# A change to a kernel

A Trainium2 kernel in Tile for eight cores. Each change is traced through the code before it is run; then its result is given, and at the end why.

## The reference

~~~python
import numpy as np
import jax
import jax.numpy as jnp
def _softmax(x, axis=-1):
    return jax.nn.softmax(x, axis=axis)
def _gelu(x):
    return jax.nn.gelu(x, approximate=True)
def _silu(x):
    return jax.nn.silu(x)
def _sigmoid(x):
    return jax.nn.sigmoid(x)
def _layernorm(x, axis=-1, eps=1e-05):
    m = jnp.mean(x, axis=axis, keepdims=True)
    v = jnp.var(x, axis=axis, keepdims=True)
    return (x - m) / jnp.sqrt(v + eps)
def _scatter_add(tgt, idx, src, axis=0):
    return tgt.at[idx].add(src)
def _segment_sum(src, seg, n):
    return jax.ops.segment_sum(src, seg, n)
kernel_name = 'mk_seq_postln_d1_jaxref_r8_63142f'
def setup_float32(seed: int=0):
    np.random.seed(seed)
    _w = jnp.asarray
    def _L0_attn_setup():
        import jax, jax.numpy as jnp
        import numpy as np
        import math
        N_HEAD = 16
        N_EMBD = 128
        HEAD_D = N_EMBD // N_HEAD
        BASE = 1250
        def rope(Y):
            d = Y.shape[-1]
            t = Y.shape[-2]
            theta = BASE ** (-2.0 * jnp.arange(d // 2, dtype=Y.dtype) / d)
            theta2 = jnp.concatenate([theta, theta], axis=0)
            pos = jnp.arange(1, t + 1, dtype=Y.dtype)
            C = pos[:, None] * theta2[None, :]
            cos, sin = (jnp.cos(C), jnp.sin(C))
            Y2 = jnp.concatenate([-Y[..., d // 2:], Y[..., :d // 2]], axis=-1)
            return Y * cos + Y2 * sin
        key = jax.random.key(0)
        ks = jax.random.split(key, 9)
        s = 0.02
        x = jax.random.normal(ks[0], (4, 256, N_EMBD), dtype=jnp.float32)
        Wq = jax.random.normal(ks[1], (N_EMBD, N_EMBD), dtype=jnp.float32) * s
        bq = jnp.zeros((N_EMBD,), dtype=jnp.float32)
        Wk = jax.random.normal(ks[2], (N_EMBD, N_EMBD), dtype=jnp.float32) * s
        bk = jnp.zeros((N_EMBD,), dtype=jnp.float32)
        Wv = jax.random.normal(ks[3], (N_EMBD, N_EMBD), dtype=jnp.float32) * s
        bv = jnp.zeros((N_EMBD,), dtype=jnp.float32)
        Wo = jax.random.normal(ks[4], (N_EMBD, N_EMBD), dtype=jnp.float32) * s
        bo = jnp.zeros((N_EMBD,), dtype=jnp.float32)
        return {'x': x, 'Wq': Wq, 'bq': bq, 'Wk': Wk, 'bk': bk, 'Wv': Wv, 'bv': bv, 'Wo': Wo, 'bo': bo}
    _L0_attn_in = _L0_attn_setup()
    def _L0_ffn_setup():
        import jax, jax.numpy as jnp
        import numpy as np
        key = jax.random.key(0)
        k1, k2, k3 = jax.random.split(key, 3)
        B, S, D, E, H = (4, 256, 128, 8, 128)
        x = jax.random.normal(k1, (B, S, D), dtype=jnp.float32)
        Wg = jax.random.normal(k2, (D, E), dtype=jnp.float32) / np.sqrt(D)
        We = jax.random.normal(k3, (E, D, H), dtype=jnp.float32) / np.sqrt(D)
        be = jnp.zeros((E, H), dtype=jnp.float32)
        return {'x': x, 'Wg': Wg, 'We': We, 'be': be}
    _L0_ffn_in = _L0_ffn_setup()
    _d = {'L0_attn_x': _L0_attn_in['x'], 'L0_attn_Wq': _L0_attn_in['Wq'], 'L0_attn_bq': _L0_attn_in['bq'], 'L0_attn_Wk': _L0_attn_in['Wk'], 'L0_attn_bk': _L0_attn_in['bk'], 'L0_attn_Wv': _L0_attn_in['Wv'], 'L0_attn_bv': _L0_attn_in['bv'], 'L0_attn_Wo': _L0_attn_in['Wo'], 'L0_attn_bo': _L0_attn_in['bo'], 'L0_ffn_Wg': _L0_ffn_in['Wg'], 'L0_ffn_We': _L0_ffn_in['We'], 'L0_ffn_be': _L0_ffn_in['be']}
    _x0 = _d['L0_attn_x']
    _d['L0_attn_x'] = jax.random.normal(jax.random.fold_in(jax.random.key(0), 1), (16, 512, 128), dtype=_x0.dtype)
    del _x0
    return _d
def reference_float32(L0_attn_x, L0_attn_Wq, L0_attn_bq, L0_attn_Wk, L0_attn_bk, L0_attn_Wv, L0_attn_bv, L0_attn_Wo, L0_attn_bo, L0_ffn_Wg, L0_ffn_We, L0_ffn_be):
    def _L0_attn_ref(x, Wq, bq, Wk, bk, Wv, bv, Wo, bo):
        import jax, jax.numpy as jnp
        import numpy as np
        import math
        N_HEAD = 16
        N_EMBD = 128
        HEAD_D = N_EMBD // N_HEAD
        BASE = 1250
        def rope(Y):
            d = Y.shape[-1]
            t = Y.shape[-2]
            theta = BASE ** (-2.0 * jnp.arange(d // 2, dtype=Y.dtype) / d)
            theta2 = jnp.concatenate([theta, theta], axis=0)
            pos = jnp.arange(1, t + 1, dtype=Y.dtype)
            C = pos[:, None] * theta2[None, :]
            cos, sin = (jnp.cos(C), jnp.sin(C))
            Y2 = jnp.concatenate([-Y[..., d // 2:], Y[..., :d // 2]], axis=-1)
            return Y * cos + Y2 * sin
        b, t, _ = x.shape
        def split_heads(y):
            return y.reshape(b, t, N_HEAD, HEAD_D).transpose(0, 2, 1, 3)
        q = split_heads(x @ Wq.T + bq)
        k = split_heads(x @ Wk.T + bk)
        v = split_heads(x @ Wv.T + bv)
        q, k = (rope(q), rope(k))
        scale = math.sqrt(HEAD_D)
        att = jnp.einsum('bhqd,bhkd->bhqk', q, k) / scale
        mask = jnp.tril(jnp.ones((t, t), dtype=bool))
        att = jnp.where(mask, att, -jnp.inf)
        att = jax.nn.softmax(att, axis=-1)
        y = jnp.einsum('bhqk,bhkd->bhqd', att, v)
        y = y.transpose(0, 2, 1, 3).reshape(b, t, N_EMBD)
        return y @ Wo.T + bo
    def _L0_ffn_ref(x, Wg, We, be):
        import jax, jax.numpy as jnp
        import numpy as np
        B, S, D = x.shape
        E = Wg.shape[1]
        T = B * S
        xf = x.reshape(T, D)
        gates = jax.nn.softmax(xf @ Wg, axis=-1)
        top_g, top_i = jax.lax.top_k(gates, 2)
        top_g = top_g / jnp.sum(top_g, axis=-1, keepdims=True)
        tok = jnp.arange(T)
        dispatch = jnp.zeros((E, T), dtype=gates.dtype)
        for i in range(2):
            dispatch = dispatch.at[top_i[:, i], tok].add(top_g[:, i])
        y = jnp.einsum('td,edh->eth', xf, We) + be[:, None, :]
        out = jnp.einsum('et,eth->th', dispatch, y)
        return out.reshape(B, S, -1)
    x = L0_attn_x
    x = _layernorm(x + _L0_attn_ref(x, L0_attn_Wq, L0_attn_bq, L0_attn_Wk, L0_attn_bk, L0_attn_Wv, L0_attn_bv, L0_attn_Wo, L0_attn_bo), axis=-1)
    x = _layernorm(x + _L0_ffn_ref(x, L0_ffn_Wg, L0_ffn_We, L0_ffn_be), axis=-1)
    return x
_drawn_inputs = setup_float32
def setup_float32(seed=0):
    import zlib
    import numpy as np
    out = dict(_drawn_inputs(seed))
    spreads = {'L0_attn_bq': (0.0, 0.8),
     'L0_attn_bk': (0.0, 0.8),
     'L0_attn_bv': (0.0, 0.1),
     'L0_attn_bo': (0.0, 0.1),
     'L0_ffn_be': (0.0, 0.1)}
    factors = {'L0_attn_Wq': 8.0, 'L0_attn_Wk': 5.692}
    for name, (base, spread) in spreads.items():
        noise = np.random.default_rng([zlib.crc32(name.encode()), seed]).standard_normal(out[name].shape)
        drawn = base * np.exp(spread * noise) if base else spread * noise
        out[name] = jnp.asarray(drawn.astype(out[name].dtype))
    for name, factor in factors.items():
        out[name] = (out[name] * factor).astype(out[name].dtype)
    return out
def setup_inputs():
    return {k: jnp.asarray(v).astype(jnp.bfloat16) for k, v in setup_float32(0).items()}
def reference(**inputs):
    out = reference_float32(**{k: v.astype(jnp.float32) for k, v in inputs.items()})
    return jax.tree.map(lambda v: v.astype(jnp.bfloat16), out)
~~~

## The kernel

This version passes the check below. Parts that the changes do not touch are left out, as marked.

~~~python
import numpy as np
import ml_dtypes
from collections import deque
from contextlib import ExitStack
import concourse.bass as bass
from concourse import mybir
BF = mybir.dt.bfloat16
F32 = mybir.dt.float32
AF = mybir.ActivationFunctionType
OP = mybir.AluOpType
AX = mybir.AxisListType
ET = mybir.EngineType
bf16 = ml_dtypes.bfloat16
def input_shard_spec():
    return {"L0_attn_x": (("core_a", "core_b", "hbm"), None, None)}
def _consts():
    c = {}
    I = np.eye(128, dtype=np.float32)
    R = np.zeros((128, 128), np.float32)
    for h in range(16):
        for d in range(8):
            if d < 4:
                R[h * 8 + d + 4, h * 8 + d] = -1.0
            else:
                R[h * 8 + d - 4, h * 8 + d] = 1.0
    C = I - 1.0 / 128
    row0 = np.zeros((128, 128), np.float32)
    row0[0] = 1.0
    c["mats"] = np.concatenate([I, R], 1).astype(bf16)
    c["mats2"] = np.concatenate([C, np.zeros((128, 16)), row0], 1).astype(bf16)
    theta = 1250.0 ** (-2.0 * np.arange(4) / 8)
    pos = np.arange(1, 513)
    ang = theta[:, None].astype(np.float32) * pos[None, :].astype(np.float32)
    cos = np.tile(np.cos(ang), (32, 1))
    sin = np.tile(np.sin(ang), (32, 1))
    s = 1 / np.sqrt(8.0)
    cs = np.stack([cos * s, sin * s, cos, sin], 1).astype(bf16)
    c["cs"] = np.stack([cs[:, :, :256], cs[:, :, 256:]], 0)
    km = np.zeros((128, 8), np.float32)
    for p in range(128):
        km[p, p % 64 // 8] = 1
    c["km"] = km
    return c
def kernel(tc, ins, outs):
    nc = tc.nc
    K = _consts()
    x, out = ins["L0_attn_x"], outs[0]
    d_mats = nc.inline_tensor(K["mats"], name="c_mats")
    d_mats2 = nc.inline_tensor(K["mats2"], name="c_mats2")
    d_cs = nc.inline_tensor(K["cs"], name="c_cs")
    d_km = nc.inline_tensor(K["km"], name="c_km")
    W = {k: ins["L0_attn_" + k] for k in ("Wq", "Wk", "Wv", "Wo", "bq", "bk", "bv", "bo")}
    with ExitStack() as es:
        cp = es.enter_context(tc.sbuf_pool(name="const", bufs=1))
# ... lines 55 to 57 left out
        M_BUFS = {"m": 2, "l": 1, "s": 2}
        LO, HI = 1e-30, 1e30
        U = [(0, 0, (0, 1)), (0, 1, (0, 1)), (1, 0, (0, 1)), (1, 1, (0,)), (1, 1, (1,))]
# ... lines 61 to 64 left out
        mats = cp.tile([128, 256], BF, name="mats")
        ident, rotm = mats[:, 0:128], mats[:, 128:256]
        M = cp.tile([128, 272], BF, name="M")
        cen, row0 = M[:, 0:128], M[:, 144:272]
        xsA = cp.tile([128, 4, 2, 128], BF, name="xsA")
        xs = [xsA[:, u] for u in range(4)]
        w_sb = {k: cp.tile([128, 128], BF, name="w" + k) for k in ("Wq", "Wk", "Wv", "Wo")}
        cs = [cp.tile([128, 4, 256], BF, name=f"cs{i}") for i in range(2)]
        km = cp.tile([128, 8], F32, name="km")
        we = cp.tile([128, 8, 128], BF, name="we")
        bcol = {k: cp.tile([128, 1], BF, name="c" + k) for k in ("bq", "bk", "bv", "bo")}
        beS = cp.tile([128, 2, 128], BF, name="beS")
        def ldx(eng, u):
            eng.dma_start(out=xs[u], in_=x[u // 2, (u % 2) * 256:(u % 2) * 256 + 256].rearrange("(t p) d -> p t d", p=128))
        def ldb(eng, k):
            eng.dma_start(out=bcol[k][:], in_=W[k].rearrange("(p o) -> p o", o=1))
        nc.sync.dma_start(out=mats[:], in_=d_mats[:, :])
        nc.scalar.dma_start(out=w_sb["Wq"][:], in_=W["Wq"][:, :])
        ldx(nc.sync, 0)
        nc.scalar.dma_start(out=w_sb["Wk"][:], in_=W["Wk"][:, :])
        ldb(nc.sync, "bq")
        ldb(nc.scalar, "bk")
        nc.scalar.preload_act_table_set("natural_log_exp_and_others")
        nc.sync.dma_start(out=cs[0][:], in_=d_cs[0])
        nc.sync.dma_start(out=km[:], in_=d_km[:, :])
        nc.sync.dma_start(out=w_sb["Wv"][:], in_=W["Wv"][:, :])
        ldx(nc.sync, 1)
        nc.sync.dma_start(out=cs[1][:], in_=d_cs[1])
        ldx(nc.sync, 2)
        ldx(nc.sync, 3)
        nc.sync.dma_start(out=M[:], in_=d_mats2[:, :])
        nc.sync.dma_start(out=M[:, 128:136], in_=ins["L0_ffn_Wg"][:, :])
        nc.sync.dma_start(out=w_sb["Wo"][:], in_=W["Wo"][:, :])
        ldb(nc.sync, "bv")
        ldb(nc.sync, "bo")
        xall = cp.tile([128, 8, 1024], BF, name="xall")
        rsA = cp.tile([128, 8, 16], F32, name="rsA")
        fl = cp.tile([128, 8], F32, name="fl")
        flall = cp.tile([128, 8, 8], F32, name="flall")
        nc.gpsimd.memzero(fl[:])
        va = [cp.tile([128, 2, 16, 9], BF, name=f"va{u}") for u in range(4)]
        kM = [cp.tile([128, 8, 256], BF, name=f"kM{u}") for u in range(4)]
        epsc = cp.tile([128, 2], F32, name="epsc")
        onesm = cp.tile([128, 512], BF, name="onesm")
        nc.vector.memset(onesm[:], 1.0)
        nc.vector.memset(epsc[:, 0:1], 1e-5)
        nc.vector.memset(epsc[:, 1:2], 1e-10)
        nc.gpsimd.memset(va[0][:], 1.0)
        nc.gpsimd.memzero(kM[2][:])
        nc.gpsimd.memset(va[2][:], 1.0)
        nc.gpsimd.memset(va[1][:], 1.0)
        nc.gpsimd.memset(va[3][:], 1.0)
        nc.gpsimd.dma_start(out=we[:], in_=ins["L0_ffn_We"].rearrange("e d h -> d e h"))
        nc.gpsimd.memzero(beS[:])
        for i in range(2):
            nc.gpsimd.dma_start(out=beS[8 * i:8 * i + 8, i, :], in_=ins["L0_ffn_be"][:, :])
        dr = es.enter_context(tc.tile_pool(name="dram", bufs=1, space=bass.MemoryType.DRAM))
        kc = dr.tile([128, 256], BF, name="kc")
        kd = dr.tile([128, 2048], BF, name="kd")
        nc.sync.dma_start(out=kd[:], in_=kM[2][:].rearrange("p h c -> p (h c)"))
        kd_diag = [bass.AP(kd[:].tensor, kd[:].offset + g * 64 * 2048, [[8 * 2048 + 256, 8], [2048, 8], [1, 256]]) for g in range(2)]
        d_disp = [dr.tile([16, 128], BF, name=f"d_disp{i}") for i in range(3)]
        dispB = [cp.tile([128, 16, 128], BF, name=f"dispB{i}") for i in range(3)]
        dpad = [cp.tile([128, 128], BF, name=f"dpad{i}") for i in range(5)]
        for t in dpad:
            nc.gpsimd.memzero(t[:])
        brow = cp.tile([128, 144], BF, name="brow")
        nc.gpsimd.memzero(brow[:])
        wqT = cp.tile([128, 256], BF, name="wqT")
        wkT = cp.tile([128, 256], BF, name="wkT")
        wvT = cp.tile([128, 128], BF, name="wvT")
        woM = cp.tile([128, 144], BF, name="woM")
        brot = cp.tile([128, 2], F32, name="brot")
        bres = cp.tile([128, 1], F32, name="bres")
        xT = [cp.tile([128, 256], BF, name=f"xT{u}") for u in range(4)]
        qT = [cp.tile([128, 256], BF, name=f"qT{u}") for u in range(4)]
        oT = [cp.tile([128, 256], BF, name=f"oT{i}") for i in range(4)]
        res = [cp.tile([128, 2, 128], BF, name=f"res{i}") for i in range(4)]
        every = [cp.tile([128, 8, 256], BF, name=f"every{i}") for i in range(4)]
        def mk(u, slots, kb):
            b, H, qts = U[u]
            qs = [q for q in qts if 2 * H + q >= kb]
            w = 128 * len(qs)
            n = 512 // w
            return [(u, [(8 * f + r, kb, 512 * f + i * w, w) for i, r in enumerate(slots[g:g + n]) for f in range(2)])
                    for g in range(0, len(slots), n)]
        lo, hi = list(range(4)), list(range(4, 8))
        S = []
        for u, hd, kbs in ((0, lo, (0, 1)), (0, hi, (0, 1)), (1, lo, (0, 1)), (2, lo, (0, 1)), (2, hi, (0, 1)),
                           (1, hi, (0, 1)), (1, lo, (2, 3)), (1, hi, (2, 3)),
                           (3, lo, (2, 0, 1)), (3, hi, (2, 0, 1)), (4, lo, (3, 0, 1, 2)), (4, hi, (3, 0, 1, 2))):
            for kb in kbs:
                S += mk(u, hd, kb)
        clk = {"PE": 1.7, "ACT": 0.0, "DVE": 3.0, "SP": 0.0, "Pool": 0.0}
        exps = [0]
        LAT = 0.22
        def free_act(t):
            return exps[0] >= len(S) and max(t, clk["ACT"]) + 1.0 < max(t, clk["DVE"]) + 0.6
        m_live = {"m": [], "l": [], "s": []}
        late = []
        have = {('q', 0), ('k', 0)}
        def mt(shape, dt=F32, nm="m", tag="m"):
            if exps[0] >= len(S) and use_s(tag):
                tag = "s"
            lv = m_live[tag]
            n = M_BUFS[tag]
            assert len(lv) < n or not lv[-n]
            lv.append(True)
            if tag == "s":
                return (tag, len(lv) - 1), ps_s.tile(shape, dt, name=nm, tag="sc")
            return (tag, len(lv) - 1), (ps_m if tag == "m" else ps_l).tile(shape, dt, name=nm, tag=tag)
        m_time = {}
        def tag_time(tag, cnt=1):
            t = 0.0
            lv = m_live[tag]
            for i in range(cnt):
                j = len(lv) + i - M_BUFS[tag]
                if j >= 0:
                    if lv[j]:
                        return None
                    t = max(t, m_time.get((tag, j), 0.0))
            return t
        def use_s(tag):
            a, b = tag_time(tag), tag_time("s")
            return a is None or (b is not None and b < a)
        def mfree(ix):
            m_live[ix[0]][ix[1]] = False
        def wprep(k, dst, n, act, tag="m"):
            ix, p = mt([128, 512], tag=tag)
            nc.tensor.matmul(p[:, :n], w_sb[k][:], mats[:, :n], start=True, stop=True)
            if act:
                nc.scalar.copy(dst[:], p[:, :n])
            else:
                nc.vector.tensor_copy(out=dst[:], in_=p[:, :n])
            mfree(ix)
# ... lines 200 to 224 left out
        def xpose_pe(w):
            ix, p = mt([128, 2, 128], BF, "mt")
            for i in range(2):
                nc.tensor.transpose(p[:, i], xs[w][:, i], ident)
            return ix, p
        def xpose_dve(w, ixp):
            ix, p = ixp
            nc.vector.tensor_copy(out=xT[w][:], in_=p[:].rearrange("a b c -> a (b c)"))
            mfree(ix)
        def rope_mm(w, src):
            ix, p = mt([128, 2, 256])
            for r in range(2):
                nc.tensor.matmul(p[:, r], src[:, r * 128:(r + 1) * 128], xT[w][:], start=True, stop=True)
            return ix, p
        def rope_dve(w, ixp, dst, bk, bi, ci):
            ix, p = ixp
            t = wk.tile([128, 2, 256], BF, name="ropet")
            for r in range(2):
                bias = bcol[bk][:] if r == 0 else brot[:, bi:bi + 1]
                nc.vector.scalar_tensor_tensor(t[:, r], p[:, r], bias, cs[w % 2][:, ci + r], op0=OP.add, op1=OP.mult)
            nc.vector.tensor_add(dst, t[:, 0], t[:, 1])
            mfree(ix)
        kk = [cp.tile([128, 256], BF, name=f"kk{w}") for w in range(4)]
        def mask(w, r):
            nc.vector.tensor_scalar(kM[w][:, r], kk[w][:], km[:, r:r + 1], None, op0=OP.mult)
        def masks(w):
            if w in (1, 3):
                clk["SP"] = max(clk["SP"], clk["DVE"]) + 5.5
                nc.sync.dma_start(out=kc[:], in_=kk[w][:])
                for g in range(2):
                    nc.sync.dma_start(out=kd_diag[g], in_=kc[64 * g:64 * g + 64, :].rearrange("(h j) c -> h j c", j=8))
                nc.sync.dma_start(out=kM[w][:], in_=kd[:].rearrange("p (h c) -> p h c", c=256))
                return
            for r in range(4):
                mask(w, r)
            for h in (4, 12, 5, 13, 6, 14, 7, 15):
                clk["SP"] = max(clk["SP"], clk["DVE"]) + 0.56
                nc.sync.dma_start(out=kM[w][8 * h:8 * h + 8, h % 8], in_=kk[w][8 * h:8 * h + 8, :])
        def v_pe(w):
            ix, p = mt([128, 2, 128])
            for kb in range(2):
                nc.tensor.matmul(p[:, kb], xT[w][:, kb * 128:(kb + 1) * 128], wvT[:], start=True, stop=True)
            return ix, p
        def v_dve(w, ixp):
            ix, p = ixp
            nc.vector.tensor_copy(out=va[w][:, :, :, 0:8], in_=p[:].rearrange("p k (h d) -> p k h d", d=8))
            mfree(ix)
        def proj_x(w):
            yield "PE", 0.14, 1
            a = xpose_pe(w)
            yield "DVE", 0.2, 0
            xpose_dve(w, a)
        def proj_q(w):
            yield "PE", 0.27, 1
            pq = rope_mm(w, wqT)
            yield "DVE", 1.1, 0
            rope_dve(w, pq, qT[w][:], "bq", 0, 0)
            have.add(("q", w))
        def proj_k(w):
            yield "PE", 0.27, 1
            pk = rope_mm(w, wkT)
            yield "DVE", 1.1 + (0.8 if w == 2 else 0), 0
            rope_dve(w, pk, kk[w][:], "bk", 1, 2)
            masks(w)
            have.add(("k", w))
        def proj_v(w):
            yield "PE", 0.14, 1
            a = v_pe(w)
            yield "DVE", 0.33, 0
            v_dve(w, a)
        def proj(w):
            yield from proj_x(w)
            if w == 1:
                yield from proj_q(w)
            else:
                yield from proj_k(w)
                yield from proj_q(w)
                yield from proj_v(w)
        def proj_kv(w):
            yield from proj_k(w)
            yield from proj_v(w)
        def guard():
            mm = cp.tile([128, 2], F32, name="gmm")
# ... lines 308 to 319 left out
            flm = cp.tile([128, 1], BF, name="flm")
# ... lines 321 to 327 left out
        fli = cp.tile([1, 1], mybir.dt.int32, name="fli")
        def post(u, tail=False):
# ... lines 330 to 339 left out
            on = wk.tile([128, 2, 16, 8], BF, name="on")[:, :nt]
# ... lines 341 to 361 left out
        def ffn(xTu, oTu, nt, dp, rs_t, tail=False, j=None):
            B = [128, nt, 8]
            xv = xTu.rearrange("d (p i) -> d i p", i=nt)
            ov = oTu.rearrange("d (p i) -> d i p", i=nt)
            def centre():
                ix, p = mt([128, 512])
                nc.tensor.matmul(p[:, :128 * nt], cen, xv, start=True, stop=False)
                nc.tensor.matmul(p[:, :128 * nt], woM[:, 0:128], ov, start=False, stop=True)
                return ix, p
# ... lines 371 to 381 left out
            lg = sm.tile([128, 2, 8], F32, name="lg")[:, :nt]
            st = sm.tile([128, 2, 6], F32, name="st")[:, :nt]
            mv = sm.tile([128, 2, 2], F32, name="mv")[:, :nt]
# ... lines 385 to 391 left out
            top = sm.tile([128, 2, 8], F32, name="top")[:, :nt]
            for i in range(nt):
                nc.vector.max(top[:, i], lg[:, i])
            e = sm.tile([128, 2, 8], F32, name="e")[:, :nt]
# ... lines 396 to 398 left out
            lnv = sm.tile([128, 2], F32, name="lnv")[:, :nt]
            rstd = sm.tile([128, 2], F32, name="rstd")[:, :nt]
            std = sm.tile([128, 2], F32, name="std")[:, :nt]
            nc.scalar.activation(lnv, mv[:, :, 1], AF.Ln, bias=epsc[:, 0:1])
            nc.scalar.activation(rstd, lnv, AF.Exp, scale=-0.5)
            ee = sm.tile([128, 2, 8], F32, name="ee")[:, :nt]
# ... lines 405 to 413 left out
            rcT = wk.tile([128, 256], BF, name="rcT")
# ... lines 415 to 419 left out
            def we_mm():
                i, eh = blocks.pop(0)
                ix, p = mt([128, 4, 128], tag="s" if tail else "m")
                nc.tensor.matmul(p[:], rcv[:, i], we[:, eh * 4:eh * 4 + 4], start=True, stop=True)
                pend.append((ix, p, i, eh))
# ... lines 425 to 429 left out
            em = sm.tile([128, 2, 8], F32, name="em")[:, :nt]
            den = sm.tile([128, 2], F32, name="den")[:, :nt]
# ... lines 432 to 434 left out
            rden = sm.tile([128, 2], F32, name="rden")[:, :nt]
            nc.vector.reciprocal(rden, den)
            boosts.clear() if j is None else boosts.pop(3 + j, None)
            dT = sm.tile([128, 128], BF, name="dT")
# ... lines 439 to 442 left out
            else:
                disp = sm.tile([128, 2, 8], F32, name="disp")[:, :nt]
            nc.vector.tensor_tensor(disp, em, rden.unsqueeze(2).to_broadcast(B), op=OP.mult)
            nc.vector.tensor_tensor(dp[:, 0:8 * nt].rearrange("p (a b) -> p a b", b=8), disp, std.unsqueeze(2).to_broadcast(B), op=OP.mult)
            if j is not None:
# ... lines 448 to 457 left out
                prod = wk.tile([128, 2, 8, 128], BF, name="prod")
# ... lines 459 to 474 left out
            prod = wk.tile([128, 2, 8, 128], BF, name="prod")
# ... lines 476 to 516 left out
        def ffn_end(nt, ix, acc, mv, rs_t):
            yield "DVE", 0.35 + 0.28 * nt, 0
            st2 = sm.tile([128, 2, 6], F32, name="st2")[:, :nt]
            mv2 = sm.tile([128, 2, 2], F32, name="mv2")[:, :nt]
# ... lines 521 to 524 left out
            vv = sm.tile([128, 2], F32, name="vv")[:, :nt]
            nc.vector.scalar_tensor_tensor(vv, mv[:, :, 1], 1e-5, mv2[:, :, 1], op0=OP.mult, op1=OP.add)
            early = exps[0] < len(S) - 3
            if early:
                cc2 = wk.tile([128, 2, 128], F32, name="cc2")[:, :nt]
# ... lines 530 to 535 left out
            rstd2 = sm.tile([128, 2], F32, name="rstd2")[:, :nt]
            nc.scalar.activation(rstd2, vv, AF.Exp, scale=-0.5)
            yield "DVE", (0.2 if early else 0.32) * nt, 0
            for i in range(nt):
                if early:
                    nc.vector.tensor_scalar(rs_t[:, i], cc2[:, i], rstd2[:, i:i + 1], None, op0=OP.mult)
                else:
                    nc.vector.tensor_scalar(rs_t[:, i], acc[:, i], mv2[:, i, 0:1], rstd2[:, i:i + 1], op0=OP.subtract, op1=OP.mult)
            if not early:
                mfree(ix)
        pts = {}
        blk = {}
        po_t = {}
        done_g = set()
        cnt_u = {u: 16 * len(U[u][2]) for u in range(len(U))}
        def emit_scores(n):
            u, s = S[n]
            b, H, qts = U[u]
            sc = ps_s.tile([128, 1024], F32, name="sc")
            q1 = (qts[-1] + 1) * 128
            for h, kb, c0, w in s:
                half = slice(64 * (h // 8), 64 * (h // 8) + 64)
                nc.tensor.matmul(sc[:, c0:c0 + w], kM[b * 2 + kb // 2][half, h % 8, (kb % 2) * 128:(kb % 2) * 128 + 128],
                                 qT[b * 2 + H][half, q1 - w:q1], start=True, stop=True)
            return sc
        def emit_exp(n, sc):
            u, s = S[n]
            b, H, qts = U[u]
            pt = pp.tile([128, 1024], BF, name="pt")
            nc.scalar.activation(pt[:], sc[:], AF.Exp)
            pts[n] = pt
            kb, w = s[0][1], s[0][3]
            q0 = qts[-1] + 1 - w // 128
            for h, _, c0, _ in s:
                for j in range(w // 128):
                    blk[(u, q0 + j, h, kb)] = (n, c0 + 128 * j)
            if 2 * H + q0 == kb:
                v = pt[:].rearrange("p (c x) -> p c x", x=w)[:, :, 0:128]
                nc.gpsimd.affine_select(out=v, in_=v, pattern=[[0, 1024 // w], [1, 128]], compare_op=OP.is_ge,
                                        fill=0.0, base=0, channel_multiplier=-1)
            out_g = []
            for h, _, _, _ in s:
                for q in qts:
                    if (u, q, h) not in done_g and all((u, q, h, k) in blk for k in range(2 * H + q + 1)):
                        done_g.add((u, q, h))
                        out_g.append((u, q, h))
            return out_g
        def emit_pv(g, pe_end):
            u, q, h = g
            b, H, qts = U[u]
            if u not in po_t:
                po_t[u] = ps_o.tile([128, len(qts), 16, 9], F32, name="po")
# ... lines 588 to 598 left out
        po_free = []
        o_done = []
        gens = []
        def add_gen(g, prio, ready, late_gate=False):
            gens.append([prio, ready, next(g), g])
        with tc.manual_schedule(engines={ET.PE, ET.Activation, ET.DVE, ET.SP}):
# ... lines 605 to 613 left out
            nc.tensor.matmul(p[:, 0:1], rotm, bcol["bq"][:], start=True, stop=True)
            nc.tensor.matmul(p[:, 1:2], rotm, bcol["bk"][:], start=True, stop=True)
            nc.vector.tensor_copy(out=brot[:], in_=p[:, :2])
            mfree(ix)
            iq, pq = rope_mm(0, wqT)
            pk = rope_mm(0, wkT)
            ix, p = mt([128, 512], tag="l")
# ... lines 621 to 623 left out
            tq = wk.tile([128, 2, 256], BF, name="tq")
            for r in range(2):
                bias = bcol["bq"][:] if r == 0 else brot[:, 0:1]
                nc.scalar.activation(tq[:, r], pq[:, r], AF.Identity, bias=bias)
            mfree(iq)
            rope_dve(0, pk, kk[0][:], "bk", 1, 2)
            nc.vector.tensor_tensor(tq[:], tq[:], cs[0][:, 0:2], op=OP.mult)
            nc.vector.tensor_add(qT[0][:], tq[:, 0], tq[:, 1])
            for r in (0, 1):
                mask(0, r)
            scs = {0: emit_scores(0)}
            for r in (2, 3):
                mask(0, r)
            wprep("Wv", wvT, 128, False)
            scs[1] = emit_scores(1)
            v_dve(0, v_pe(0))
            for r in range(4, 8):
                mask(0, r)
            N = len(S)
            sc_done = {0: 0.0, 1: 0.6}
            exp_end = {}
            nexp, nsc = 0, 2
            pvq = deque()
# ... lines 647 to 652 left out
            def slot_time(k):
                t = 0.0
                for tag, cnt in (k if isinstance(k, dict) else {"m": k}).items():
                    a = tag_time(tag, cnt)
                    if nexp >= N:
                        b = tag_time("s", cnt)
                        a = b if a is None else a if b is None else min(a, b)
                    if a is None:
                        return None
                    t = max(t, a)
                return t
            while nexp < N or pvq or gens or pending:
                for p_ in list(pending):
                    if p_[0] <= max(clk["ACT"], clk["DVE"]):
                        pending.remove(p_)
                        add_gen(p_[2], p_[1], p_[0])
                if not gens and not pvq and nexp >= N and pending:
                    p_ = pending.pop(0)
                    add_gen(p_[2], p_[1], p_[0])
                cand = []
                sc_t = None
                if nsc < N:
                    u, st_ = S[nsc]
                    need = {("q", U[u][0] * 2 + U[u][1])} | {("k", U[u][0] * 2 + e[1] // 2) for e in st_}
                    if need <= have and nsc - 2 in exp_end:
                        sc_t = max(clk["PE"], exp_end[nsc - 2] + LAT)
                        cand.append((sc_t, exp_end[nsc - 2] - 0.5, "sc", None))
                if nexp < N and nexp in sc_done:
                    cand.append((max(clk["ACT"], sc_done[nexp] + LAT), 2, "exp", None))
                if pvq:
                    g = pvq[0]
                    if g[0] in po_t or not po_t or len(po_free) == len(po_t):
                        t = max(clk["PE"], pv_ready[g] + LAT, po_time + LAT if g[0] not in po_t else 0.0)
                        if True:
                            cand.append((t, pv_ready[g], "pv", None))
                last = None
                for i, (prio, ready, req, g) in sorted(enumerate(gens), key=lambda e: e[1][0] != 1):
                    eng, dur, k = req[:3]
                    if len(req) > 3 and not req[3]:
                        continue
                    if len(req) > 4:
                        ready = max(ready, req[4])
                    t = max(clk[eng], ready)
                    if k:
                        ts = slot_time(k)
                        if ts is None:
                            continue
                        t = max(t, ts + LAT)
                    if prio == 1:
                        last = (eng, t)
                    elif last and last[0] == eng and t < last[1] < t + dur - 0.1:
                        continue
                    if eng == "PE" and sc_t is not None and t + dur > sc_t + 0.25 and t < ready + 0.8:
                        continue
                    boost = 3.0 * (prio <= 1) + boosts.get(prio, 0.0) + 2.0 * (holder[0] is g and m_live["l"][-1])
                    cand.append((t, ready - boost if eng != "ACT" else -1.0, "gen", i))
                if not cand and pending:
                    p_ = pending.pop(0)
                    add_gen(p_[2], p_[1], p_[0])
                    continue
                assert cand, (nsc, nexp, [(g_[0], g_[2]) for g_ in gens], pvq, po_free, list(po_t), have)
                t, _, kind, i = min(cand, key=lambda c: (round(c[0], 2), c[1]))
                if kind == "sc":
                    scs[nsc] = emit_scores(nsc)
                    clk["PE"] = t + 0.3
                    sc_done[nsc] = clk["PE"]
                    nsc += 1
                elif kind == "exp":
# ... lines 721 to 723 left out
                    u, st_ = S[nexp]
                    kb, w = st_[0][1], st_[0][3]
                    rdy = clk["ACT"]
                    if 2 * U[u][1] + U[u][2][-1] + 1 - w // 128 == kb:
                        clk["Pool"] = max(clk["Pool"], rdy + LAT) + (1.03 if w == 128 else 0.58)
                        rdy = clk["Pool"]
                    for g in new:
                        pvq.append(g)
                        pv_ready[g] = max([rdy] + [pv_ready.get(("b",) + (g[0], g[1], g[2]), 0.0)])
                    for h, _, _, _ in st_:
                        for q in U[u][2]:
# ... lines 735 to 742 left out
                else:
                    prio, ready, req, g = gens[i]
                    eng, dur = req[:2]
                    if eng == "PE" and len(po_free) == len(U):
                        if junk[0] is None:
                            junk[0] = ps_o.tile([128, 512], F32, name="po")
# ... lines 749 to 767 left out
        with tc.If(safe < 128):
# ... lines 769 to 772 left out
            with tc.For_i(0, 16, 1) as bi:
                xb = cp.tile([128, 4, 128], BF, name="s_x")
                nc.sync.dma_start(out=xb[:], in_=xall[:].rearrange("p r (c f) -> p (r c) f", c=2)[:, bass.ds(bi, 1), :].rearrange("p o (t d) -> p (o t) d", d=128))
                xTb = cp.tile([128, 512], BF, name="s_xT")
                qb = cp.tile([128, 512], BF, name="s_q")
                kb_ = cp.tile([128, 512], BF, name="s_k")
                vb = cp.tile([128, 4, 128], BF, name="s_v")
                ob = cp.tile([128, 4, 128], BF, name="s_o")
                oTb = cp.tile([128, 512], BF, name="s_oT")
                kh = cp.tile([128, 512], BF, name="s_kh")
                sb = cp.tile([128, 512], F32, name="s_s")
                pb = cp.tile([128, 512], BF, name="s_p")
                pT = cp.tile([128, 128], BF, name="s_pT")
                tr = cp.tile([128, 2, 256], BF, name="s_t")
                sdp = cp.tile([128, 128], BF, name="s_dp")
                mx = cp.tile([128, 1], F32, name="s_mx")
                sm_ = cp.tile([128, 1], F32, name="s_sm")
                rs_t = [cp.tile([128, 2, 128], BF, name=f"s_r{i}") for i in range(2)]
# ... lines 791 to 796 left out
                for hf in range(2):
                    cols = slice(hf * 256, hf * 256 + 256)
                    for src, dst, bk, bi_, ci in ((wqT, qb, "bq", 0, 0), (wkT, kb_, "bk", 1, 2)):
                        ix, p = mt([128, 2, 256])
                        for r in range(2):
                            nc.tensor.matmul(p[:, r], src[:, r * 128:(r + 1) * 128], xTb[:, cols], start=True, stop=True)
                            bias = bcol[bk][:] if r == 0 else brot[:, bi_:bi_ + 1]
                            nc.vector.scalar_tensor_tensor(tr[:, r], p[:, r], bias, cs[hf][:, ci + r], op0=OP.add, op1=OP.mult)
                        nc.vector.tensor_add(dst[:, cols], tr[:, 0], tr[:, 1])
                        mfree(ix)
                for t in range(4):
                    ix, p = mt([128, 128])
                    nc.tensor.matmul(p[:], xTb[:, t * 128:(t + 1) * 128], wvT[:], start=True, stop=True)
                    nc.vector.tensor_copy(out=vb[:, t], in_=p[:])
                    mfree(ix)
                for h in range(16):
                    nc.vector.tensor_scalar(kh[:], kb_[:], km[:, h % 8:h % 8 + 1], None, op0=OP.mult)
                    half = slice(64 * (h // 8), 64 * (h // 8) + 64)
                    for qt in range(4):
                        n = (qt + 1) * 128
                        ix, p = mt([128, 512])
                        nc.tensor.matmul(p[:, :n], qb[half, qt * 128:n], kh[half, :n], start=True, stop=True)
                        nc.vector.tensor_copy(out=sb[:, :n], in_=p[:, :n])
                        mfree(ix)
                        nc.gpsimd.affine_select(out=sb[:, qt * 128:n], in_=sb[:, qt * 128:n], pattern=[[-1, 128]], compare_op=OP.is_ge,
                                                fill=-1e30, base=0, channel_multiplier=1)
                        nc.vector.reduce_max(mx[:], sb[:, :n], axis=AX.X)
                        nc.vector.tensor_scalar(mx[:], mx[:], -1.0, None, op0=OP.mult)
                        nc.scalar.activation(pb[:, :n], sb[:, :n], AF.Exp, bias=mx[:], accum_out=sm_[:])
                        nc.vector.reciprocal(sm_[:], sm_[:])
                        po_s = ps_o.tile([128, 8], F32, name="po")
                        for t in range(qt + 1):
                            ix, p = mt([128, 128], BF, "mt")
                            nc.tensor.transpose(p[:], pb[:, t * 128:(t + 1) * 128], ident)
                            nc.vector.tensor_copy(out=pT[:], in_=p[:])
                            mfree(ix)
                            nc.tensor.matmul(po_s[:], pT[:], vb[:, t, 8 * h:8 * h + 8], start=(t == 0), stop=(t == qt))
                        nc.vector.tensor_scalar(ob[:, qt, 8 * h:8 * h + 8], po_s[:], sm_[:], None, op0=OP.mult)
                for t in range(4):
# ... lines 836 to 845 left out
~~~

## The check

Each version is built for the chip and then run in the instruction-level simulator with its race detector on. The run must end, and the outputs must be finite and agree with the reference within bounds. A version can fail by a data race, a semaphore race, a deadlock, NaN or inf, wrong values, a read of memory that it has not written, or a refusal by the build. The simulator fills memory that was never written with NaN and refuses most reads of bytes that still belong to an earlier tile. Tile gives a tile its slot at its first write; tiles of one tag take their slots in the order in which the code first writes them, while other ready work may be reordered; a deadlock over slots is found when the kernel is built.

## Change 1, to the kernel above

~~~diff
--- before.py
+++ after.py
@@ -36,9 +36,9 @@
     s = 1 / np.sqrt(8.0)
     cs = np.stack([cos * s, sin * s, cos, sin], 1).astype(bf16)
     c["cs"] = np.stack([cs[:, :, :256], cs[:, :, 256:]], 0)
-    km = np.zeros((128, 8), np.float32)
+    km = np.zeros((128, 4), np.float32)
     for p in range(128):
-        km[p, p % 64 // 8] = 1
+        km[p, p % 32 // 8] = 1
     c["km"] = km
     return c
 def kernel(tc, ins, outs):
@@ -70,7 +70,7 @@
         xs = [xsA[:, u] for u in range(4)]
         w_sb = {k: cp.tile([128, 128], BF, name="w" + k) for k in ("Wq", "Wk", "Wv", "Wo")}
         cs = [cp.tile([128, 4, 256], BF, name=f"cs{i}") for i in range(2)]
-        km = cp.tile([128, 8], F32, name="km")
+        km = cp.tile([128, 4], F32, name="km")
         we = cp.tile([128, 8, 128], BF, name="we")
         bcol = {k: cp.tile([128, 1], BF, name="c" + k) for k in ("bq", "bk", "bv", "bo")}
         beS = cp.tile([128, 2, 128], BF, name="beS")
@@ -103,33 +103,34 @@
         flall = cp.tile([128, 8, 8], F32, name="flall")
         nc.gpsimd.memzero(fl[:])
         va = [cp.tile([128, 2, 16, 9], BF, name=f"va{u}") for u in range(4)]
-        kM = [cp.tile([128, 8, 256], BF, name=f"kM{u}") for u in range(4)]
+        kM = [cp.tile([128, 4, 256], BF, name=f"kM{u}") for u in range(4)]
+        qM = [cp.tile([128, 4, 256], BF, name=f"qM{u}") for u in range(4)]
         epsc = cp.tile([128, 2], F32, name="epsc")
         onesm = cp.tile([128, 512], BF, name="onesm")
         nc.vector.memset(onesm[:], 1.0)
         nc.vector.memset(epsc[:, 0:1], 1e-5)
         nc.vector.memset(epsc[:, 1:2], 1e-10)
+        nc.gpsimd.memzero(qM[0][:])
         nc.gpsimd.memset(va[0][:], 1.0)
-        nc.gpsimd.memzero(kM[2][:])
-        nc.gpsimd.memset(va[2][:], 1.0)
-        nc.gpsimd.memset(va[1][:], 1.0)
-        nc.gpsimd.memset(va[3][:], 1.0)
-        nc.gpsimd.dma_start(out=we[:], in_=ins["L0_ffn_We"].rearrange("e d h -> d e h"))
-        nc.gpsimd.memzero(beS[:])
-        for i in range(2):
-            nc.gpsimd.dma_start(out=beS[8 * i:8 * i + 8, i, :], in_=ins["L0_ffn_be"][:, :])
         dr = es.enter_context(tc.tile_pool(name="dram", bufs=1, space=bass.MemoryType.DRAM))
-        kc = dr.tile([128, 256], BF, name="kc")
-        kd = dr.tile([128, 2048], BF, name="kd")
-        nc.sync.dma_start(out=kd[:], in_=kM[2][:].rearrange("p h c -> p (h c)"))
-        kd_diag = [bass.AP(kd[:].tensor, kd[:].offset + g * 64 * 2048, [[8 * 2048 + 256, 8], [2048, 8], [1, 256]]) for g in range(2)]
         d_disp = [dr.tile([16, 128], BF, name=f"d_disp{i}") for i in range(3)]
         dispB = [cp.tile([128, 16, 128], BF, name=f"dispB{i}") for i in range(3)]
         dpad = [cp.tile([128, 128], BF, name=f"dpad{i}") for i in range(5)]
-        for t in dpad:
-            nc.gpsimd.memzero(t[:])
         brow = cp.tile([128, 144], BF, name="brow")
-        nc.gpsimd.memzero(brow[:])
+        def pool_setup():
+            nc.gpsimd.memzero(qM[2][:])
+            nc.gpsimd.memzero(qM[1][:])
+            nc.gpsimd.memset(va[2][:], 1.0)
+            nc.gpsimd.memset(va[1][:], 1.0)
+            nc.gpsimd.dma_start(out=we[:], in_=ins["L0_ffn_We"].rearrange("e d h -> d e h"))
+            nc.gpsimd.memzero(brow[:])
+            nc.gpsimd.memzero(beS[:])
+            for i in range(2):
+                nc.gpsimd.dma_start(out=beS[8 * i:8 * i + 8, i, :], in_=ins["L0_ffn_be"][:, :])
+            nc.gpsimd.memzero(qM[3][:])
+            nc.gpsimd.memset(va[3][:], 1.0)
+            for t in dpad:
+                nc.gpsimd.memzero(t[:])
         wqT = cp.tile([128, 256], BF, name="wqT")
         wkT = cp.tile([128, 256], BF, name="wkT")
         wvT = cp.tile([128, 128], BF, name="wvT")
@@ -137,7 +138,6 @@
         brot = cp.tile([128, 2], F32, name="brot")
         bres = cp.tile([128, 1], F32, name="bres")
         xT = [cp.tile([128, 256], BF, name=f"xT{u}") for u in range(4)]
-        qT = [cp.tile([128, 256], BF, name=f"qT{u}") for u in range(4)]
         oT = [cp.tile([128, 256], BF, name=f"oT{i}") for i in range(4)]
         res = [cp.tile([128, 2, 128], BF, name=f"res{i}") for i in range(4)]
         every = [cp.tile([128, 8, 256], BF, name=f"every{i}") for i in range(4)]
@@ -145,10 +145,10 @@
             b, H, qts = U[u]
             qs = [q for q in qts if 2 * H + q >= kb]
             w = 128 * len(qs)
-            n = 512 // w
-            return [(u, [(8 * f + r, kb, 512 * f + i * w, w) for i, r in enumerate(slots[g:g + n]) for f in range(2)])
-                    for g in range(0, len(slots), n)]
-        lo, hi = list(range(4)), list(range(4, 8))
+            n = 256 // w
+            return [(u, [(4 * g + r, kb, (4 * i + g) * w, w) for i, r in enumerate(slots[f:f + n]) for g in range(4)])
+                    for f in range(0, len(slots), n)]
+        lo, hi = [0, 1], [2, 3]
         S = []
         for u, hd, kbs in ((0, lo, (0, 1)), (0, hi, (0, 1)), (1, lo, (0, 1)), (2, lo, (0, 1)), (2, hi, (0, 1)),
                            (1, hi, (0, 1)), (1, lo, (2, 3)), (1, hi, (2, 3)),
@@ -162,7 +162,7 @@
             return exps[0] >= len(S) and max(t, clk["ACT"]) + 1.0 < max(t, clk["DVE"]) + 0.6
         m_live = {"m": [], "l": [], "s": []}
         late = []
-        have = {('q', 0), ('k', 0)}
+        have = {('q', 0), ('k', 0), ('v', 0)}
         def mt(shape, dt=F32, nm="m", tag="m"):
             if exps[0] >= len(S) and use_s(tag):
                 tag = "s"
@@ -236,30 +236,24 @@
             for r in range(2):
                 nc.tensor.matmul(p[:, r], src[:, r * 128:(r + 1) * 128], xT[w][:], start=True, stop=True)
             return ix, p
+        def split_q(w, a, b_):
+            for g in range(4):
+                rows = slice(32 * g, 32 * g + 32)
+                (nc.gpsimd if w == 0 and g >= 2 else nc.vector).tensor_add(qM[w][rows, g], a[rows], b_[rows])
         def rope_dve(w, ixp, dst, bk, bi, ci):
             ix, p = ixp
             t = wk.tile([128, 2, 256], BF, name="ropet")
             for r in range(2):
                 bias = bcol[bk][:] if r == 0 else brot[:, bi:bi + 1]
                 nc.vector.scalar_tensor_tensor(t[:, r], p[:, r], bias, cs[w % 2][:, ci + r], op0=OP.add, op1=OP.mult)
-            nc.vector.tensor_add(dst, t[:, 0], t[:, 1])
+            if dst is None:
+                split_q(w, t[:, 0], t[:, 1])
+            else:
+                nc.vector.tensor_add(dst, t[:, 0], t[:, 1])
             mfree(ix)
         kk = [cp.tile([128, 256], BF, name=f"kk{w}") for w in range(4)]
         def mask(w, r):
             nc.vector.tensor_scalar(kM[w][:, r], kk[w][:], km[:, r:r + 1], None, op0=OP.mult)
-        def masks(w):
-            if w in (1, 3):
-                clk["SP"] = max(clk["SP"], clk["DVE"]) + 5.5
-                nc.sync.dma_start(out=kc[:], in_=kk[w][:])
-                for g in range(2):
-                    nc.sync.dma_start(out=kd_diag[g], in_=kc[64 * g:64 * g + 64, :].rearrange("(h j) c -> h j c", j=8))
-                nc.sync.dma_start(out=kM[w][:], in_=kd[:].rearrange("p (h c) -> p h c", c=256))
-                return
-            for r in range(4):
-                mask(w, r)
-            for h in (4, 12, 5, 13, 6, 14, 7, 15):
-                clk["SP"] = max(clk["SP"], clk["DVE"]) + 0.56
-                nc.sync.dma_start(out=kM[w][8 * h:8 * h + 8, h % 8], in_=kk[w][8 * h:8 * h + 8, :])
         def v_pe(w):
             ix, p = mt([128, 2, 128])
             for kb in range(2):
@@ -277,21 +271,25 @@
         def proj_q(w):
             yield "PE", 0.27, 1
             pq = rope_mm(w, wqT)
-            yield "DVE", 1.1, 0
-            rope_dve(w, pq, qT[w][:], "bq", 0, 0)
+            yield "DVE", 1.7, 0
+            rope_dve(w, pq, None, "bq", 0, 0)
             have.add(("q", w))
         def proj_k(w):
             yield "PE", 0.27, 1
             pk = rope_mm(w, wkT)
-            yield "DVE", 1.1 + (0.8 if w == 2 else 0), 0
+            yield "DVE", 1.1, 0
             rope_dve(w, pk, kk[w][:], "bk", 1, 2)
-            masks(w)
+            for h in (0, 2):
+                yield "DVE", 0.4, 0
+                mask(w, h)
+                mask(w, h + 1)
             have.add(("k", w))
         def proj_v(w):
             yield "PE", 0.14, 1
             a = v_pe(w)
             yield "DVE", 0.33, 0
             v_dve(w, a)
+            have.add(("v", w))
         def proj(w):
             yield from proj_x(w)
             if w == 1:
@@ -553,10 +551,11 @@
             b, H, qts = U[u]
             sc = ps_s.tile([128, 1024], F32, name="sc")
             q1 = (qts[-1] + 1) * 128
-            for h, kb, c0, w in s:
-                half = slice(64 * (h // 8), 64 * (h // 8) + 64)
-                nc.tensor.matmul(sc[:, c0:c0 + w], kM[b * 2 + kb // 2][half, h % 8, (kb % 2) * 128:(kb % 2) * 128 + 128],
-                                 qT[b * 2 + H][half, q1 - w:q1], start=True, stop=True)
+            n = 512 // s[0][3]
+            for j in range(0, len(s), n):
+                h, kb, c0, w = s[j]
+                nc.tensor.matmul(sc[:, c0:c0 + 512], kM[b * 2 + kb // 2][:, h % 4, (kb % 2) * 128:(kb % 2) * 128 + 128],
+                                 qM[b * 2 + H][:, h // 4:h // 4 + n, q1 - w:q1], start=True, stop=True)
             return sc
         def emit_exp(n, sc):
             u, s = S[n]
@@ -627,20 +626,19 @@
                 nc.scalar.activation(tq[:, r], pq[:, r], AF.Identity, bias=bias)
             mfree(iq)
             rope_dve(0, pk, kk[0][:], "bk", 1, 2)
-            nc.vector.tensor_tensor(tq[:], tq[:], cs[0][:, 0:2], op=OP.mult)
-            nc.vector.tensor_add(qT[0][:], tq[:, 0], tq[:, 1])
-            for r in (0, 1):
-                mask(0, r)
+            nc.gpsimd.tensor_tensor(tq[:], tq[:], cs[0][:, 0:2], op=OP.mult)
+            mask(0, 0)
+            split_q(0, tq[:, 0], tq[:, 1])
             scs = {0: emit_scores(0)}
-            for r in (2, 3):
-                mask(0, r)
+            pool_setup()
+            mask(0, 1)
             wprep("Wv", wvT, 128, False)
             scs[1] = emit_scores(1)
             v_dve(0, v_pe(0))
-            for r in range(4, 8):
+            for r in (2, 3):
                 mask(0, r)
             N = len(S)
-            sc_done = {0: 0.0, 1: 0.6}
+            sc_done = {0: 0.0, 1: 0.9}
             exp_end = {}
             nexp, nsc = 0, 2
             pvq = deque()
@@ -681,7 +679,8 @@
                     cand.append((max(clk["ACT"], sc_done[nexp] + LAT), 2, "exp", None))
                 if pvq:
                     g = pvq[0]
-                    if g[0] in po_t or not po_t or len(po_free) == len(po_t):
+                    b_, H_, _ = U[g[0]]
+                    if all(("v", b_ * 2 + i) in have for i in range(H_ + 1)) and (g[0] in po_t or not po_t or len(po_free) == len(po_t)):
                         t = max(clk["PE"], pv_ready[g] + LAT, po_time + LAT if g[0] not in po_t else 0.0)
                         if True:
                             cand.append((t, pv_ready[g], "pv", None))
@@ -714,7 +713,7 @@
                 t, _, kind, i = min(cand, key=lambda c: (round(c[0], 2), c[1]))
                 if kind == "sc":
                     scs[nsc] = emit_scores(nsc)
-                    clk["PE"] = t + 0.3
+                    clk["PE"] = t + 0.54
                     sc_done[nsc] = clk["PE"]
                     nsc += 1
                 elif kind == "exp":
@@ -810,12 +809,12 @@
                     nc.vector.tensor_copy(out=vb[:, t], in_=p[:])
                     mfree(ix)
                 for h in range(16):
-                    nc.vector.tensor_scalar(kh[:], kb_[:], km[:, h % 8:h % 8 + 1], None, op0=OP.mult)
-                    half = slice(64 * (h // 8), 64 * (h // 8) + 64)
+                    nc.vector.tensor_scalar(kh[:], kb_[:], km[:, h % 4:h % 4 + 1], None, op0=OP.mult)
+                    rows = slice(32 * (h // 4), 32 * (h // 4) + 32)
                     for qt in range(4):
                         n = (qt + 1) * 128
                         ix, p = mt([128, 512])
-                        nc.tensor.matmul(p[:, :n], qb[half, qt * 128:n], kh[half, :n], start=True, stop=True)
+                        nc.tensor.matmul(p[:, :n], qb[rows, qt * 128:n], kh[rows, :n], start=True, stop=True)
                         nc.vector.tensor_copy(out=sb[:, :n], in_=p[:, :n])
                         mfree(ix)
                         nc.gpsimd.affine_select(out=sb[:, qt * 128:n], in_=sb[:, qt * 128:n], pattern=[[-1, 128]], compare_op=OP.is_ge,
~~~

### Trace

1. Hunks in order.
- `_consts`: `km` becomes `(128, 4)` with period 32. Its tile follows.
- `kM` shrinks to `[128, 4, 256]`. `qM`, four tiles of the same shape, replaces `qT`.
- `kc`, `kd`, `kd_diag`, the memzero of `kM[2]` and `masks` go. Pool fills and the loads of `we` and `beS` move into `pool_setup()`.
- `mk`, `lo`, `hi`: new head grouping. `have` gains `('v', w)`.
- `split_q`, and `rope_dve` with `dst is None`. `proj_q`, `proj_k` and `proj_v` change.
- `emit_scores`: two 512-column matmuls over all 128 partitions.
- Prologue: a Pool multiply, `split_q(0, ...)`, the `pool_setup()` call, fewer masks.
- pv gate on `v`; clock constants; the fallback loop uses 32-row slices.

2. The mask. `km[p, p % 32 // 8] = 1`: partition 40 gives 40 % 32 // 8 = 1. Partition 40 is head 5, dim 0, and 5 = 4*1 + 1. So `kM[w][:, r]` keeps the rows of heads r, 4+r, 8+r and 12+r, one per 32-row group. `qM[w][rows, g]` holds group g's rows of q, with zeros elsewhere. A full-K product of the two over block g therefore sums only the eight rows of head 4g+r. The algebra closes.

3. `mk` by hand.
- First trip, u=0, lo=[0,1], kb=0: `qs` has two tiles, w=256, n=1. f=0 gives r=0, heads 0, 4, 8, 12 at c0 = 0, 256, 512, 768. f=1 gives r=1.
- kb=1: only q=1 remains, w=128, n=2. r=0 has c0 = 0, 128, 256, 384 and r=1 has 512, 640, 768, 896.
- Last, u=4, `qts` is (1,), w=128 and n=2: eight entries again.
Each entry fills exactly 1024 columns. The entry count per half stays at two for w=256 and one for w=128, as before. Heads over lo and hi are r=0..3 by g=0..3, all sixteen once.

4. `emit_scores`, w=256: n=2; j=0 has h=r, c0=0 and `qM[:, 0:2]`; j=2 has h=8+r, c0=512, h // 4 = 2 and `qM[:, 2:4]`. With w=128: n=4; j=0 uses r=0 with `qM[:, 0:4]`; j=4 uses r=1 at c0=512, again `0:4`. Column order is g then q, matching c0. Is 512 output columns legal? `sc` is F32, so 512 columns are 2048 bytes, one bank, and c0 is 0 or 512. The Trainium skill's PSUM page allows exactly one bank per matmul. The flat output against a 3-D moving operand has the same form as `nc.tensor.matmul(p[:, :128 * nt], cen, xv, ...)`. Each matmul carries `start=True` in its own bank, so neither clears the other's pending sum.

5. `emit_exp`. `blk[(u, q0 + j, h, kb)] = (n, c0 + 128 * j)` uses the tuple's own c0. The causal view `(c x)` with x=w takes the first 128 columns of each head block; for u=0, kb=0 that is q=0 and for kb=1 it is q=1, the diagonal in both. `1024 // w` blocks still match. A group joins `out_g` only after every k has a `blk` entry. The body of `emit_pv` is left out in part; its key (u, q, h) is unchanged.

6. Who writes all of `kM`? `mask(w, r)` writes 128 partitions by 256 columns. For w=0: `mask(0, 0)` precedes `emit_scores(0)`, which reads r=0; `mask(0, 1)` precedes `emit_scores(1)`, r=1; r=2,3 are written before the loop. For others, `for h in (0, 2)` writes 0..3 before `have.add(("k", w))`, and scores demand that key. No part is unwritten, so the dropped memzero and the DRAM diagonal have no remaining reader.

7. Who writes all of `qM`? The off-diagonal parts come from memzero. `qM[0]` is zeroed before the manual block. `qM[1]`, `qM[2]` and `qM[3]` are zeroed in `pool_setup()`, called before the scheduling loop, hence before any `proj_q` body past its first yield. `split_q` then writes four 32-row blocks, and the dependency tracking orders memzero, add and matmul. For w=0, g=2,3 run on Pool and g=0,1 on DVE; outputs are disjoint partitions and all operands are SBUF, so Pool touches no PSUM. Starts are 0, 32, 64, 96, with both inputs in one quadrant, so the Trainium skill's VectorE hang clause for inputs in different quadrants does not arise.

8. Pool ordering in the prologue: `nc.gpsimd.tensor_tensor(tq[:], tq[:], cs[0][:, 0:2], ...)` waits for ACT. Pool's adds then read `tq` on the same partitions, which are the same Q7 core's partitions; in any case semaphores are generated for the dependency. DVE's adds wait on Pool. Could a cycle form? ACT's `tq` needs only `pq`; Pool needs ACT; DVE needs Pool; PE needs both. None points back.

9. Moved Pool fills. `va[1]`, `va[2]` and `va[3]` are set to 1.0 in `pool_setup()`, before `v_dve` for those w; `va[0]` remains earlier. The loads of `we` and `beS`, and the fills of `brow` and `dpad`, now come after `emit_scores(0)`. A reader or writer ahead of that call would break this. The printed prologue up to the call uses none of them; lines 605 to 613 and 621 to 623, as well as prep_late, are left out and cannot be judged. `dpad` and `we` appear in `ffn`, which is far later. `beS` is zeroed before its two loads within the function.

10. The pv gate. For u=1, `H_` is 1, so `v` 0 and 1 are required. ('v', 0) is preset and its `v_dve(0, ...)` is emitted before the loop. Can the gate leave `cand` empty? `proj_v` needs one m slot, which the projection generators hold only between their PE and DVE parts, which can always advance. `proj_k` frees its slot inside `rope_dve` before the new yields. So a blocked pv always has a runnable generator or a pending one. A risk remains that more exps precede a pv than `pp` has buffers; the buffer count is left out. For w=2 the delay covers `proj_q` and `proj_v`, since scores wait for q and k; for w=1 and w=3 it is similarly short. No failure follows from the printed lines.

11. Fallback: `kh` masked by `h % 4`, `rows` of 32 at `32 * (h // 4)`. h=0 takes rows 0:32; h=7 takes 32:64 with mask 3, partitions 56..63, head 7; h=15 takes 96:128. Is start 96 legal? The Trainium skill's TensorE page lists row positions 0/32/64/96. Different row tiles of one tiling mode must not write one bank and quadrant together; between a score matmul of head h and one of head h+1 lie the DVE copy, ACT exp, transposes and `po_s` chain on the same reused tiles, so they do not overlap.

12. Leftover names and space. No printed line mentions `qT`, `kd`, `kc` or `masks`. Per partition, old `kM` plus `qT` is 16384 + 2048 bytes; new `kM` plus `qM` is 8192 + 8192. Space shrinks.

13. Weighing: no fault found. The riskiest new access is the full-K read of `qM`, whose off-diagonal zeros are closed by `nc.gpsimd.memzero(qM[0][:])` and `pool_setup()`. The residue is left-out users of `brow` and the `pt` buffer count. The forecast is a pass.

Verdict before the run: it passes the check (chance of passing: 84 in 100).

### Result

The version passed the check.

## Why change 1 passed

A near version gave wrong values:

~~~text
AssertionError: relative error 6.177347e-02 > 2e-2
assert 0.06177346990100126 < 0.02
~~~

From that version to this one:

~~~diff
--- before.py
+++ after.py
@@ -163,5 +163,5 @@
         m_live = {"m": [], "l": [], "s": []}
         late = []
-        have = {('q', 0), ('k', 0)}
+        have = {('q', 0), ('k', 0), ('v', 0)}
         def mt(shape, dt=F32, nm="m", tag="m"):
             if exps[0] >= len(S) and use_s(tag):
@@ -290,4 +290,5 @@
             yield "DVE", 0.33, 0
             v_dve(w, a)
+            have.add(("v", w))
         def proj(w):
             yield from proj_x(w)
@@ -679,5 +680,6 @@
                 if pvq:
                     g = pvq[0]
-                    if g[0] in po_t or not po_t or len(po_free) == len(po_t):
+                    b_, H_, _ = U[g[0]]
+                    if all(("v", b_ * 2 + i) in have for i in range(H_ + 1)) and (g[0] in po_t or not po_t or len(po_free) == len(po_t)):
                         t = max(clk["PE"], pv_ready[g] + LAT, po_time + LAT if g[0] not in po_t else 0.0)
                         if True:
~~~

Tile derives its ordering from emission order: a read depends on the write emitted before it. The easiest break is `emit_pv` being emitted before `v_dve(w, ...)`. The lines of its body that would read `va[w]` are left out, but the repair's gate on `("v", w)`, which changes only when a pv may be chosen, shows that it needs V. No slot or score condition forbids that order. `have` gains `("k", w)` and `("q", w)` while `proj_v` is still to come: after `proj_x`, `proj` runs k, q, v (only q for w=1), and `proj_kv` runs k, v. Scores, exp and pv could then be chosen first.

Such a pv would see only the fill, for example `nc.gpsimd.memset(va[2][:], 1.0)`. That is initialised memory, so nothing is NaN or unwritten. The later copy is ordered behind the read, so there is no race, only finite wrong values.

The near version differs solely in lacking `have.add(("v", w))`, the preset `('v', 0)` and the `all(("v", b_ * 2 + i) in have ...)` test. Its message, relative error 6.177347e-02 > 2e-2, fits this. The message names no pair, so which unit was early is likely-only.

The gate closes it: `have.add(("v", w))` follows `v_dve(w, a)`, so every needed V block is emitted before its pv. The kernel before the change had no such test; in the printed lines only the `clk` estimates and priorities could keep V first. The rule comes from the code and Tile's program-order tracking.

On a chip. No chip run of this version is shown, and a pass in the simulator leaves that open.

The trace in hindsight. The forecast was right. Step 10 met the deciding line but asked only whether the gate could leave `cand` empty, not what it prevents.

Step 3, "one for w=128", counts entries of `S`; within one, 512 / 128 gives four head blocks per 512 columns. Step 8, "the same Q7 core's partitions", is false: cores count from the operand's start, so rows 64:96 belong to cores 4 and 5 in the multiply and to cores 0 and 1 in the add starting at 64; Tile's dependency orders them. Also in step 8, "ACT's `tq` needs only `pq`" is false: for r=1 the bias is `brot[:, 0:1]`, which DVE copies earlier, so ACT waits on DVE too; that copy is emitted before the Pool multiply and closes no cycle. Step 10, "the delay covers `proj_q` and `proj_v`", is false: scores already need q, so only `proj_v` remains.

Steps 5, 9 and 10 leaned partly on left-out lines; "always has a runnable generator" was a guess. The pass settles slots and moved fills for this build only.

To carry over. When a change alters the timing of generators in a hand-ordered schedule, check that each reader is gated on its producer having been emitted; a buffer prefilled with 1.0 turns a missed gate into finite wrong values.
